# A change to a kernel

A Trainium2 kernel in raw Bass. Each change is traced through the code before it is run; then its result is given, and at the end why.

## The inputs

From the reference program:

~~~python
kernel_name = 'mk_macaron_d2_jaxref_r8_d0eea1'
~~~

The reference program's inputs, by name, type and shape:

~~~text
L0_attn_hidden_states: float32 [16, 512, 128]
L0_attn_Wq: float32 [128, 128]
L0_attn_bq: float32 [128]
L0_attn_Wk: float32 [128, 128]
L0_attn_bk: float32 [128]
L0_attn_Wv: float32 [128, 128]
L0_attn_bv: float32 [128]
L0_attn_Wo: float32 [128, 128]
L0_attn_bo: float32 [128]
L0_attn_ln_w: float32 [128]
L0_attn_ln_b: float32 [128]
L0_ffn_W: float32 [128, 128]
L0_ffn_b: float32 [128]
L0_ffn_V_r: float32 [128, 32]
L0_ffn_C: float32 [128, 32]
L1_attn_Wq: float32 [128, 128]
L1_attn_bq: float32 [128]
L1_attn_Wk: float32 [128, 128]
L1_attn_bk: float32 [128]
L1_attn_Wv: float32 [128, 128]
L1_attn_bv: float32 [128]
L1_attn_Wo: float32 [128, 128]
L1_attn_bo: float32 [128]
L1_attn_src_blocks: int32 [3]
L1_attn_tgt_blocks: int32 [3]
L1_ffn_gate_w: float32 [8, 128]
L1_ffn_w1: float32 [8, 128, 128]
L1_ffn_w2: float32 [8, 128, 128]
L1_ffn_w3: float32 [8, 128, 128]
L1_ffn_w1s: float32 [1, 128, 128]
L1_ffn_w2s: float32 [1, 128, 128]
L1_ffn_w3s: float32 [1, 128, 128]
~~~

## The kernel

This version passes the check below. Parts that the changes do not touch are left out, as marked.

~~~python
from contextlib import ExitStack
import numpy as np
import concourse.bass as bass
from concourse import mybir
F32 = mybir.dt.float32
F32R = mybir.dt.float32r
I32 = mybir.dt.int32
U32 = mybir.dt.uint32
ALU = mybir.AluOpType
ACT = mybir.ActivationFunctionType
AX_X = mybir.AxisListType.X
P = 128
NB = 16
S = 512
TC = S // P
NH = 16
HD = P // NH
NG = 4
ROWS = 32
NE = 8
PAIRS = 5
MASK_BLOCK = 64
NJ = S // MASK_BLOCK
TOKENS_OF_BLOCK = MASK_BLOCK // NH
EPS = 1e-5
RSQRT_GUESS = float(0x5F3759DF)
B_RING = 0
RING = 3
B_THIRD = 3
B_UT = 4
B_TP = 5
B_SIDE = 6
ADD0 = 3 * HD
def signals(nc, ctx, prefix, names):
    return {n: ctx.enter_context(nc.semaphore(f"{prefix}_{n}")) for n in names.split()}
W_FIRST = 2 * NG
WINDOWS = 3 * NG
MAX_AT = {2: (0, 0), 3: (0, 1), 4: (0, 2), 5: (0, 3),
          6: (1, 0), 7: (1, 1), 8: (1, 2), 9: (1, 3)}
SLOTS = 16
QUADS = 3
AT_PV, AT_SUMS, AT_TURN, AT_DIVIDE, AT_STATE, AT_QUERY = 1, 2, 4, 5, 7, 8
AT_ROWS_IN, AT_ROWS, AT_ROWS_OUT = 0, 11, 12
SPLIT = 6
LN_STEPS = 4
INV_STEPS = 6
GATE_STEPS = 4
STACK_STEPS = 2
class Side:
    def __init__(self, steps):
        self.steps, self.reached = steps, set()
    def step(self):
        mark = next(self.steps, DONE)
        if mark:
            self.reached.add(mark)
    def slot(self, held):
        if not (held and HOLD in self.reached):
            self.step()
    def run_to(self, mark):
        while not {mark, DONE} & self.reached:
            self.step()
SECOND_MADE, HOLD, DONE = "second made", "hold", "done"
def idle(n):
    for _ in range(n):
        yield
FFN_SIGNALS = "ln_ready xt_psum xt_ready y_ready xb_ready y_added"
MOE_SIGNALS = ("ln_ready xt_psum xt_ready xt_hi_ready xt_split logits_ready shifted exped gates_ready gu_ready tanh_ready "
               "h_ready ht_ready ht_copied down_ready added")
PRE_SIGNALS = ("x1_ready ln_ready xt_psum xt_ready qkv_psum v_ready hi_ready extra_ready dup_ready lo_ready "
               "op_psum op_act op_dve res_ready")
OUT_SIGNALS = "ot_psum ot_ready y_ready"
WIN_SIGNALS = ("st_ready exp_done pv_done ut_copied sm_ready sm_read tp_full tp_read state_ready qt_ready "
               "mx_ready qm_ready o0_ready")
class Plan:
    def __init__(self, parts):
        self.active = [w for w in range(WINDOWS) if ("first" if w < W_FIRST else "second") in parts]
        self.maxes = [w for w in MAX_AT if ("first", "second")[MAX_AT[w][0]] in parts]
        self.ring = []
        for w in range(WINDOWS):
            for u in range(SLOTS):
                if w in self.active:
                    self.ring.append(("st", w, u))
                if w in self.maxes:
                    self.ring.append(("sm", w, u))
        self.place = {unit: i for i, unit in enumerate(self.ring)}
    def rank(self, w):
        return sum(v < w for v in self.active)
    def max_rank(self, w):
        return sum(v < w for v in self.maxes)
    def number(self, unit):
        kind, w, i = unit
        return SLOTS * (self.rank(w) if kind == "st" else self.max_rank(w)) + i
    def bank(self, unit):
        return B_RING + self.place[unit] % RING
    def last_in_bank(self, unit):
        i = self.place[unit]
        return self.ring[i - RING] if i >= RING else None
def build(nc, x, ffn_wT, ffn_vT, ffn_cT, ffn_b, wqkv0, bqkv0, wo0, bo0, lnw, lnb,
          wqkv1, bqkv1, wo1, bo1, src, tgt, gateT, w13, w2, ident, consts, out):
    with ExitStack() as ctx:
        def sb(name, shape, dt=F32):
            return ctx.enter_context(nc.sbuf_tensor(name, shape, dt))
        ps = ctx.enter_context(nc.psum_tensor("ps", [P, 8, 512], F32))
# ... lines 104 to 124 left out
        maskb = sb("maskb", [P, NJ])
        x_next = sb("x_next", [P, TC, P])
        x_a = sb("x_a", [P, TC, P])
        x_b = sb("x_b", [P, TC, P])
        x_c = sb("x_c", [P, TC, P])
        R = sb("R", [P, TC, P])
        xn = sb("xn", [P, TC, P])
        xT = sb("xT", [P, S])
        O = [sb(f"O{i}", [P, TC, P]) for i in range(2)]
        stats = sb("stats", [P, TC, 6])
        mv = sb("mv", [P, TC, 2])
        rs_v = sb("rs_v", [P, P])
        rs_y = sb("rs_y", [P, P])
        rs_t = sb("rs_t", [P, P])
        stack = sb("stack", [P, TC * NH, ROWS])
        qstack = sb("qstack", [P, TC * NG, ROWS])
        extra = sb("extra", [P, 4, NJ])
        kpad = [sb(f"kpad{i}", [P, NH, S], F32R) for i in range(2)]
        qT = [sb(f"qT{i}", [P, NG * S], F32R) for i in range(2)]
        v_sb = [sb(f"v_sb{i}", [P, TC, NH, ROWS]) for i in range(2)]
        vT_all = sb("vT_all", [P, NG * S])
# ... lines 146 to 162 left out
        first = sb("first", [P, TC, NE])
# ... lines 164 to 167 left out
        loaded = ctx.enter_context(nc.semaphore("loaded"))
        zeroed = ctx.enter_context(nc.semaphore("zeroed"))
        prep = ctx.enter_context(nc.semaphore("prep"))
        weff_psum = ctx.enter_context(nc.semaphore("weff_psum"))
# ... lines 172 to 181 left out
        with nc.Block() as setup:
            @setup.sync
            def _(sp):
                for dst, source in loads:
                    sp.dma_start(dst, source).then_inc(loaded, 16)
                sp.wait_ge(loaded, 16 * len(loads))
            @setup.gpsimd
            def _(pool):
                zero = [extra[:], kpad[0][:].bitcast(F32), kpad[1][:].bitcast(F32), v_sb[0][:], qstack[:], mx[:],
                        gate[:], x_next[:], x_a[:], x_b[:], O[0][:], O[1][:]]
                for t in zero:
                    nc.gpsimd.memset(t, 0.0).then_inc(zeroed, 1)
                pool.wait_ge(zeroed, len(zero))
                nc.gpsimd.memset(extra[:, 0, 0:1], 1.0).then_inc(zeroed, 1)
                nc.gpsimd.memset(v_sb[0][:, :, :, HD:HD + 1], 1.0).then_inc(zeroed, 1)
                nc.gpsimd.memset(gate[:, :, NE:NE + 1], 1.0).then_inc(zeroed, 1)
            @setup.tensor
            def _(pe):
                pe.wait_ge(loaded, 16 * len(loads))
                nc.tensor.matmul(ps[:, B_SIDE, 0:P], vT[:], cT[:], start=True, stop=True).then_inc(weff_psum, 1)
            @setup.vector
            def _(dve):
                n = [0]
                def link(ins):
                    n[0] += 1
                    ins.then_inc(prep, 1)
                    dve.wait_ge(prep, n[0])
                dve.wait_ge(loaded, 16 * len(loads))
                dve.wait_ge(weff_psum, 1)
                link(nc.vector.tensor_tensor(weff[:], ps[:, B_SIDE, 0:P], weff[:], ALU.add))
                link(nc.vector.tensor_copy(w13_hi[:], w13_sb))
                link(nc.vector.tensor_tensor(w13_lo[:], w13_sb, w13_hi[:].bitcast(F32), ALU.subtract))
                link(nc.vector.tensor_scalar(weff[:], weff[:], 0.5, None, ALU.mult))
                link(nc.vector.tensor_scalar(bffn[:], bffn[:], 0.5, None, ALU.mult))
                scale = float(HD) ** -0.5
                link(nc.vector.tensor_scalar(wqkv[1][:, 0:P], wqkv[1][:, 0:P], scale, None, ALU.mult))
                link(nc.vector.tensor_scalar(bqkv[1][:, 0:P], bqkv[1][:, 0:P], scale, None, ALU.mult))
                link(nc.vector.tensor_copy(pairs_f[:], pairs_i[:]))
                own = con[:, 3 * NJ:3 * NJ + 1]
                for r in range(3):
                    link(nc.vector.tensor_scalar(hit[:, r, :], con[:, 2 * NJ:3 * NJ], pairs_f[:, 1, r:r + 1], None,
                                                 ALU.is_equal))
                    link(nc.vector.tensor_scalar(pairs_f[:, 0, r:r + 1], pairs_f[:, 0, r:r + 1], own, None,
                                                 ALU.is_equal))
                    link(nc.vector.tensor_scalar(hit[:, r, :], hit[:, r, :], pairs_f[:, 0, r:r + 1], None, ALU.mult))
                    link(nc.vector.tensor_tensor(maskb[:], con[:, 0:NJ] if r == 0 else maskb[:], hit[:, r, :],
                                                 ALU.max))
                link(nc.vector.tensor_scalar(maskb[:], maskb[:], -1.0, 1e9, ALU.add, ALU.mult))
                dve.wait_ge(zeroed, 1)
                link(nc.vector.tensor_copy(extra[:, 2, :], con[:, NJ:2 * NJ]))
                link(nc.vector.tensor_copy(extra[:, 3, :], maskb[:]))
        moved = ctx.enter_context(nc.semaphore("moved"))
        x_loaded = ctx.enter_context(nc.semaphore("x_loaded"))
        stored = ctx.enter_context(nc.semaphore("stored"))
        dve_step = ctx.enter_context(nc.semaphore("dve_step"))
        pool_step = ctx.enter_context(nc.semaphore("pool_step"))
        ffn = [signals(nc, ctx, f"ffn{k}", FFN_SIGNALS) for k in range(2)]
        moe = [signals(nc, ctx, f"moe{k}", MOE_SIGNALS) for k in range(2)]
        pre = [signals(nc, ctx, f"pre{k}", PRE_SIGNALS) for k in range(2)]
        res = [signals(nc, ctx, f"out{k}", OUT_SIGNALS) for k in range(2)]
        win = signals(nc, ctx, "win", WIN_SIGNALS)
        turn_seen = ctx.enter_context(nc.semaphore("turn_seen"))
        turn_begun = ctx.enter_context(nc.semaphore("turn_begun"))
        turn_end = ctx.enter_context(nc.semaphore("turn_end"))
        turn_go = ctx.enter_context(nc.semaphore("turn_go"))
# ... lines 247 to 250 left out
        KINDS = ("kq", "kqv")
        UNITS = [(tc, ep) for tc in range(TC) for ep in range(PAIRS)]
        def experts_of(ep):
            return 2 if ep < PAIRS - 1 else 1
        def unit_bank(n):
            return ps[:, (B_SIDE, B_SIDE + 1, B_THIRD)[n % 3], :]
        def bank_blocks(a, n):
            if a == 0:
                return [stack[:, tc * NH + NG * n:tc * NH + NG * n + NG, :] for tc in range(TC)]
            return [stack[:, NG * c:NG * c + NG, :] for c in range(4 * n, 4 * n + 4)]
        def token_view(a):
            if a == 0:
                return stack[:].rearrange("p (c h) e -> p c h e", c=TC)
            return stack[:].rearrange("p (h c) e -> p c h e", c=TC)
        def all_kinds(a):
            return "".join(NG * k for k in KINDS[a] + "w" * a)
        def copies(a, n, part):
            return all_kinds(a)[n] == "k" or n % 2 == part
        def copied(a, n, part):
            return sum(copies(a, i, part) for i in range(n))
        def operand_copies(a, n, part):
# ... lines 272 to 274 left out
            if kind == "k":
                pairs = []
                for j in range(2 * part, 2 * part + 2):
                    rows = slice(ROWS * j, ROWS * (j + 1))
                    if a == 0:
                        pairs.append((kpad[0][rows, NG * j + g, :], bank[rows, :]))
                    else:
                        dst = kpad[1][rows, NG * j:NG * j + NG, :].rearrange("r h (t c) -> r c (h t)", c=NH)
                        pairs.append((dst[:, 4 * g:4 * g + 4, :], by_four[rows, :, :]))
# ... lines 284 to 286 left out
            if a == 0:
                return [(qT[0][:, g * S:(g + 1) * S], bank)]
            dst = (qT[1] if kind == "q" else vT_all)[:].rearrange("p (x c) -> p c x", c=NH)
            return [(dst[:, 4 * g:4 * g + 4, :], by_four)]
        FULL = frozenset(("next", "first", "second", "last"))
        def turns(eng, turn):
            turn(-1, frozenset(("next",)))
            turn(0, frozenset(("next", "first")))
            turn(1, FULL - {"last"})
            with eng.Fori(2, NB) as b:
                turn(b, FULL)
            turn(NB, frozenset(("second", "last")))
            turn(NB + 1, frozenset(("last",)))
        def run_turn(parts, slot_work, start_second, dense, experts, prelude, output):
            def steps():
                if "second" in parts:
                    yield from experts(0)
                    yield from prelude(1)
                    yield SECOND_MADE
                if "last" in parts:
                    yield from output(1)
                    yield from experts(1)
                if "next" in parts:
                    yield from dense(0)
                if "first" in parts:
                    yield HOLD
                    yield from output(0)
                    yield from dense(1)
                if "next" in parts:
                    yield from prelude(0)
            plan = Plan(parts)
            side = Side(steps())
            for w in range(WINDOWS + 1):
                if w == SPLIT and "second" in parts:
                    side.run_to(SECOND_MADE)
                    start_second()
                for u in range(SLOTS if w < WINDOWS else AT_DIVIDE + 1):
                    slot_work(plan, w, u)
                    if plan.active:
                        side.slot((w, u) <= (W_FIRST, AT_DIVIDE))
            side.run_to(DONE)
        block = ctx.enter_context(nc.Block())
        @block.sync
        def _(sp):
            def turn(b, parts):
                if "next" in parts:
                    sp.dma_start(x_next[:], x_dram[(b + 1) % NB]).then_inc(x_loaded, 16)
                if "last" in parts:
                    sp.wait_ge(moe[1]["added"], len(UNITS))
                    sp.dma_start(out_dram[b - 2], x_c[:]).then_inc(stored, 16)
                    sp.wait_ge(stored, 16)
                sp.wait_ge(turn_end, (b + 2) * 4)
                sp.sem_inc(turn_seen, 1)
                for s in cleared:
                    sp.sem_clear(s)
                sp.sem_inc(turn_go, 1)
            turns(sp, turn)
        @block.tensor
        def _(pe):
            def turn_chunks(source, bank):
                for tc in range(TC):
                    ins = nc.tensor.transpose(ps[:, bank, tc * P:(tc + 1) * P], source[:, tc, :], id_sb[:])
                return ins
            def project(weight, width, bank):
                for tc in range(TC):
                    ins = nc.tensor.matmul(ps[:, bank, tc * width:(tc + 1) * width], xT[:, tc * P:(tc + 1) * P],
                                           weight, start=True, stop=True)
                return ins
            def dense(k):
                s = ffn[k]
                yield from idle(LN_STEPS)
                pe.wait_ge(s["ln_ready"], TC)
                turn_chunks(xn, B_SIDE).then_inc(s["xt_psum"], 1)
                yield
                pe.wait_ge(s["xt_ready"], 1)
                project(weff[:], P, B_SIDE + 1).then_inc(s["y_ready"], 1)
                yield
                yield
            def output(a):
                s = res[a]
                if a == 0:
                    pe.wait_ge(win["o0_ready"], 1)
                    pe.wait_ge(ffn[0]["y_added"], 1)
                turn_chunks(O[a], B_SIDE).then_inc(s["ot_psum"], 1)
                yield
                pe.wait_ge(s["ot_ready"], 1)
                project(wo[a][:], P, B_SIDE + 1).then_inc(s["y_ready"], 1)
                yield
                yield
            def prelude(a):
                s = pre[a]
                yield from idle((1 if a else 2) * LN_STEPS)
                pe.wait_ge(s["ln_ready"], TC)
                turn_chunks(xn, B_SIDE).then_inc(s["xt_psum"], 1)
                yield
                pe.wait_ge(s["xt_ready"], 1)
                for tc in range(TC):
                    if tc >= 2:
                        pe.wait_ge(s["v_ready"], tc - 1)
                    nc.tensor.matmul(ps[:, B_SIDE + tc % 2, 0:3 * P], xT[:, tc * P:(tc + 1) * P], wqkv[a][:],
                                     start=True, stop=True).then_inc(s["qkv_psum"], 1)
                    yield
                yield
                if a == 0:
                    yield from idle(INV_STEPS)
                def fill(n, blocks):
                    if n >= 2:
                        pe.wait_ge(s["op_act"], copied(a, n - 1, 0))
                        pe.wait_ge(s["op_dve"], copied(a, n - 1, 1))
                    for i, t in enumerate(blocks):
                        ins = nc.tensor.transpose(ps[:, B_SIDE + n % 2, i * P:(i + 1) * P], t, id_sb[:])
                    ins.then_inc(s["op_psum"], 1)
                for i, kind in enumerate(KINDS[a]):
                    yield from idle(STACK_STEPS)
                    if kind == "v":
                        pe.wait_ge(s["extra_ready"], i + 1)
                        pe.wait_ge(s["lo_ready"], i + 1)
                    else:
                        pe.wait_ge(s["v_ready"], TC)
                        pe.wait_ge(s["lo_ready"], i + 1)
                        pe.wait_ge(s["dup_ready"], i + 1)
                        pe.wait_ge(s["extra_ready"], i + 1)
                    for n in range(NG):
                        fill(NG * i + n, bank_blocks(a, n))
                        yield
                    yield
                if a == 1:
                    pe.wait_ge(s["op_act"], copied(a, 3 * NG, 0))
                    pe.wait_ge(s["op_dve"], copied(a, 3 * NG, 1))
                    for g in range(NG):
                        fill(3 * NG + g, [vT_all[:, g * S + kc * P:g * S + (kc + 1) * P] for kc in range(TC)])
                        yield
                    yield
                    pe.wait_ge(s["op_act"], copied(1, 4 * NG, 0))
                    pe.wait_ge(s["op_dve"], copied(1, 4 * NG, 1))
            def experts(k):
                s = moe[k]
                yield from idle(LN_STEPS)
                pe.wait_ge(s["ln_ready"], TC)
                turn_chunks(xn, B_SIDE).then_inc(s["xt_psum"], 1)
                yield
                pe.wait_ge(s["xt_ready"], 1)
                project(gate_sb[:], NE, B_SIDE + 1).then_inc(s["logits_ready"], 1)
                yield from idle(2 + GATE_STEPS)
                pe.wait_ge(s["gates_ready"], 1)
                pe.wait_ge(s["xt_split"], 1)
                yield
                for n in range(len(UNITS) + 2):
                    if n >= 2:
                        m = n - 2
                        pe.wait_ge(s["ht_copied"], m + 1)
                        ep = UNITS[m][1]
                        for i in range(experts_of(ep)):
                            ins = nc.tensor.matmul(unit_bank(m)[:, 2 * P:3 * P], hT[m % 2][:, i * P:(i + 1) * P],
                                                   w2_sb[:, 2 * ep + i, :], start=(i == 0),
                                                   stop=(i == experts_of(ep) - 1))
                        ins.then_inc(s["down_ready"], 1)
                    if n < len(UNITS):
                        tc, ep = UNITS[n]
                        cols = 2 * P * experts_of(ep)
                        if n >= 3:
                            pe.wait_ge(s["added"], n - 2)
                        hi, lo = (t[:, tc * P:(tc + 1) * P] for t in (xT_hi, xT_lo))
                        w_hi, w_lo = (t[:, 4 * P * ep:4 * P * ep + cols] for t in (w13_hi, w13_lo))
                        nc.tensor.matmul(unit_bank(n)[:, 0:cols], hi, w_hi, start=True, stop=False)
                        nc.tensor.matmul(unit_bank(n)[:, 0:cols], hi, w_lo, start=False, stop=False)
                        nc.tensor.matmul(unit_bank(n)[:, 0:cols], lo, w_hi,
                                         start=False, stop=True).then_inc(s["gu_ready"], 1)
                    yield
                    if 1 <= n <= len(UNITS):
                        m = n - 1
                        pe.wait_ge(s["h_ready"], m + 1)
                        for i in range(experts_of(UNITS[m][1])):
                            ins = nc.tensor.transpose(unit_bank(m)[:, i * P:(i + 1) * P],
                                                      hb[m % 2][:, i * P:(i + 1) * P], id_sb[:])
                        ins.then_inc(s["ht_ready"], 1)
                    yield
            def tp_fill(plan, blocks):
                if tp_n[0]:
                    pe.wait_ge(win["tp_read"], tp_n[0])
                for i, t in enumerate(blocks):
                    ins = nc.tensor.transpose(ps[:, B_TP, i * P:(i + 1) * P], t, id_sb[:])
                tp_n[0] += 1
                ins.then_inc(win["tp_full"], 1)
            def ring_wait(plan, unit):
                last = plan.last_in_bank(unit)
                if last:
                    pe.wait_ge(win["exp_done" if last[0] == "st" else "sm_read"], plan.number(last) + 1)
            def values(plan, w, kc):
                a, n = int(w >= W_FIRST), TC * plan.rank(w) + kc
                pe.wait_ge(win["exp_done"], NG * (n + 1))
                if kc == 0 and plan.rank(w):
                    pe.wait_ge(win["ut_copied"], plan.rank(w))
                for j in range(NG):
                    ins = nc.tensor.matmul(ps[ROWS * j:ROWS * (j + 1), B_UT, :],
                                           v_sb[a][:, kc, NG * (w % NG) + j, :], probs[:, n % QUADS, j, :],
                                           start=(kc == 0), stop=(kc == TC - 1))
                ins.then_inc(win["pv_done"], 1)
# ... lines 485 to 517 left out
            tp_n = [0]
            def turn(b, parts):
                tp_n[0] = 0
                run_turn(parts, slot_work, lambda: None, dense, experts, prelude, output)
                pe.drain().then_inc(turn_end, 1)
                pe.wait_ge(turn_go, b + 2)
                pe.sem_inc(turn_begun, 1)
            turns(pe, turn)
        @block.scalar
        def _(act):
            def copy_T(s, psum="xt_psum", ready="xt_ready"):
                act.wait_ge(s[psum], 1)
                nc.scalar.activation(xT[:], ps[:, B_SIDE, :], ACT.Copy).then_inc(s[ready], 1)
            def move(dst, source):
                moves[0] += 1
                nc.scalar.activation(dst[:], source[:], ACT.Copy).then_inc(moved, 1)
                act.wait_ge(moved, moves[0])
            def move_to_last():
                if "last" in now[0]:
                    act.wait_ge(stored, 16)
                act.wait_ge(pre[1]["res_ready"], 1)
                move(x_c, x_b)
            def dense(k):
                yield from idle(LN_STEPS)
                copy_T(ffn[k])
                yield
                yield
                yield
            def output(a):
                if a == 0 and "second" in now[0]:
                    move_to_last()
                copy_T(res[a], "ot_psum", "ot_ready")
                yield
                yield
                yield
            def prelude(a):
                s = pre[a]
                yield from idle(LN_STEPS)
                if a == 0 and "first" in now[0]:
                    act.wait_ge(ffn[1]["y_added"], 1)
                    move(x_b, x_a)
                yield from idle(0 if a else LN_STEPS)
                if a == 0:
                    act.wait_ge(s["xt_psum"], 1)
                    nc.scalar.activation(xT[:], ps[:, B_SIDE, :], ACT.Identity, bias=lnb_sb[:],
                                         scale=lnw_sb[:]).then_inc(s["xt_ready"], 1)
                else:
                    copy_T(s)
                yield
                yield from idle(5 if a else 5 + INV_STEPS)
                if a == 0:
                    act.wait_ge(s["res_ready"], 1)
                    move(x_a, x_next)
                for n, kind in enumerate(all_kinds(a)):
                    if n % NG == 0 and kind != "w":
                        yield from idle(STACK_STEPS)
                    if n % NG == 0:
                        yield
                    if copies(a, n, 0):
                        act.wait_ge(s["op_psum"], n + 1)
                        for dst, source in operand_copies(a, n, 0):
                            ins = nc.scalar.activation(dst, source, ACT.Copy)
                        ins.then_inc(s["op_act"], 1)
                    yield
            def experts(k):
                s = moe[k]
                yield from idle(LN_STEPS)
                copy_T(s)
                yield from idle(3)
                act.wait_ge(s["shifted"], 1)
                nc.scalar.activation(el[:], el[:], ACT.Exp).then_inc(s["exped"], 1)
                yield from idle(GATE_STEPS)
                act.wait_ge(s["gates_ready"], 1)
                yield
                for n in range(len(UNITS) + 2):
                    if n < len(UNITS):
                        tc, ep = UNITS[n]
                        act.wait_ge(s["gu_ready"], n + 1)
                        for i in range(experts_of(ep)):
                            e = 2 * ep + i
                            ins = nc.scalar.activation(th[n % 2][:, i * P:(i + 1) * P],
                                                       unit_bank(n)[:, 2 * P * i:2 * P * i + P],
                                                       ACT.Tanh, scale=gate_half[:, tc, e:e + 1])
                        ins.then_inc(s["tanh_ready"], 1)
                    yield
                    if 1 <= n <= len(UNITS):
                        m = n - 1
                        cols = P * experts_of(UNITS[m][1])
                        act.wait_ge(s["ht_ready"], m + 1)
                        nc.scalar.activation(hT[m % 2][:, 0:cols], unit_bank(m)[:, 0:cols],
                                             ACT.Copy).then_inc(s["ht_copied"], 1)
                    yield
            def slot_work(plan, w, u):
                if w in plan.active:
                    n = SLOTS * plan.rank(w) + u
                    quad = n // NG
                    if u % NG == 0 and quad >= QUADS:
                        act.wait_ge(win["pv_done"], quad - QUADS + 1)
                    act.wait_ge(win["st_ready"], n + 1)
                    nc.scalar.activation(probs[:, quad % QUADS, u % NG, :], ps[:, plan.bank(("st", w, u)), :],
                                         ACT.Exp).then_inc(win["exp_done"], 1)
            moves, now = [0], [None]
            def turn(b, parts):
                moves[0], now[0] = 0, parts
                run_turn(parts, slot_work, lambda: None, dense, experts, prelude, output)
                if "second" in parts and "first" not in parts:
                    move_to_last()
                act.drain().then_inc(turn_end, 1)
                act.wait_ge(turn_go, b + 2)
                act.sem_inc(turn_begun, 1)
            turns(act, turn)
        @block.vector
        def _(dve):
            steps = [0]
            def link(ins):
                steps[0] += 1
                ins.then_inc(dve_step, 1)
                dve.wait_ge(dve_step, steps[0])
            def rsqrt(v, y, t):
                link(nc.vector.tensor_scalar(y.bitcast(I32), v.bitcast(I32), -0.5, RSQRT_GUESS, ALU.mult, ALU.add))
                for i in range(3):
                    if i:
                        yield
                    link(nc.vector.scalar_tensor_tensor(out=t, in0=y, scalar=-0.5, in1=y, op0=ALU.mult,
                                                        op1=ALU.mult))
                    link(nc.vector.tensor_tensor(t, t, v, ALU.mult))
                    link(nc.vector.scalar_tensor_tensor(out=y, in0=t, scalar=1.5, in1=y, op0=ALU.add, op1=ALU.mult))
            def layernorm(src_tile, dst_tile, ready, v, y, t):
                for tc in range(TC):
                    ins = nc.vector.bn_stats(stats[:, tc, :], src_tile[:, tc, :])
                link(ins)
                for tc in range(TC):
                    ins = nc.vector.bn_aggr(mv[:, tc, :], stats[:, tc, :])
                link(ins)
                link(nc.vector.tensor_scalar(v, mv[:, :, 1], EPS, None, ALU.add))
                yield
                yield from rsqrt(v, y, t)
                for tc in range(TC):
                    nc.vector.tensor_scalar(dst_tile[:, tc, :], src_tile[:, tc, :], mv[:, tc, 0:1], y[:, tc:tc + 1],
                                            ALU.subtract, ALU.mult).then_inc(ready, 1)
                yield
            rs = (rs_v[:, 0:TC], rs_y[:, 0:TC], rs_t[:, 0:TC])
            def add_output(s, X):
                dve.wait_ge(s["y_ready"], 1)
                link(nc.vector.tensor_tensor(X[:].rearrange("p c d -> p (c d)"), ps[:, B_SIDE + 1, :],
                                             X[:].rearrange("p c d -> p (c d)"), ALU.add))
            def dense(k):
                X = (x_next, x_a)[k]
                if k == 0:
                    dve.wait_ge(x_loaded, 16)
                yield from layernorm(X, xn, ffn[k]["ln_ready"], *rs)
                yield
                yield
                dve.wait_ge(ffn[k]["xb_ready"], 1)
                add_output(ffn[k], X)
                dve.sem_inc(ffn[k]["y_added"], 1)
                yield
            def output(a):
                yield
                yield
                add_output(res[a], (x_a, x_c)[a])
                yield
            def prelude(a):
                s = pre[a]
                X = (x_next, x_b)[a]
                if a == 0:
                    yield from layernorm(X, R, s["x1_ready"], *rs)
                    dve.wait_ge(s["x1_ready"], TC)
                    yield from layernorm(R, xn, s["ln_ready"], *rs)
                else:
                    yield from layernorm(X, xn, s["ln_ready"], *rs)
                yield
                yield
                for tc in range(TC):
                    bank = ps[:, B_SIDE + tc % 2, :]
                    dve.wait_ge(s["qkv_psum"], tc + 1)
                    nc.vector.tensor_tensor(qkv[:, tc, :], bank[:, 0:2 * P], bqkv[a][:, 0:2 * P], ALU.add)
                    dst = v_sb[0][:, tc, :, 0:HD] if a == 0 else \
                        squares[:, tc, 0:P].rearrange("p (h d) -> p h d", d=HD)
                    nc.vector.tensor_tensor(dst, bank[:, 2 * P:3 * P].rearrange("p (h d) -> p h d", d=HD),
# ... lines 698 to 701 left out
                if a == 0:
                    link(nc.vector.tensor_tensor(squares, qkv, qkv, ALU.mult))
                    link(nc.vector.tensor_reduce(rs_v[:].rearrange("p (c h) -> p c h", c=TC),
                                                 squares.rearrange("p c (h d) -> p c h d", d=HD), AX_X, ALU.add))
                    yield
# ... lines 707 to 715 left out
                for n, kind in enumerate(all_kinds(a)):
                    i = n // NG
                    if n % NG == 0 and kind != "w":
                        if i:
                            dve.wait_ge(s["op_psum"], NG * i)
                        if kind == "v":
                            nc.vector.tensor_copy(view[:, :, :, 0:HD], squares[:, :, 0:P].rearrange(
                                "p c (h d) -> p c h d", d=HD)).then_inc(s["lo_ready"], 1)
                        else:
                            off = P if kind == "k" else 0
                            source = qkv[:, :, off:off + P].rearrange("p c (h d) -> p c h d", d=HD)
                            lo = HD if kind == "k" else 2 * HD
                            nc.vector.tensor_copy(view[:, :, :, 0:HD].bitcast(F32R), source).then_inc(s["hi_ready"], 1)
                            dve.wait_ge(s["hi_ready"], i + 1)
                            nc.vector.tensor_tensor(view[:, :, :, lo:lo + HD].bitcast(F32R), source,
                                                    view[:, :, :, 0:HD], ALU.subtract).then_inc(s["lo_ready"], 1)
                        yield from idle(STACK_STEPS)
                    if n % NG == 0:
                        yield
                    if copies(a, n, 1):
                        dve.wait_ge(s["op_psum"], n + 1)
                        for dst, source in operand_copies(a, n, 1):
                            ins = nc.vector.tensor_copy(dst, source)
                        ins.then_inc(s["op_dve"], 1)
                    yield
            def experts(k):
                s = moe[k]
                X = (x_b, x_c)[k]
                yield from layernorm(X, xn, s["ln_ready"], *rs)
                yield
                dve.wait_ge(s["xt_ready"], 1)
                nc.vector.tensor_copy(xT_hi[:], xT[:]).then_inc(s["xt_hi_ready"], 1)
                yield
                dve.wait_ge(s["logits_ready"], 1)
                logits = ps[:, B_SIDE + 1, 0:TC * NE].rearrange("p (c e) -> p c e", e=NE)
                link(nc.vector.tensor_reduce(lmax[:], logits, AX_X, ALU.max))
                nc.vector.tensor_tensor(el[:], logits, lmax[:].unsqueeze(2).to_broadcast([P, TC, NE]),
                                        ALU.subtract).then_inc(s["shifted"], 1)
                yield
                dve.wait_ge(s["xt_hi_ready"], 1)
                nc.vector.tensor_tensor(xT_lo[:], xT[:], xT_hi[:].bitcast(F32), ALU.subtract).then_inc(s["xt_split"], 1)
                yield
                dve.wait_ge(s["exped"], 1)
                link(nc.vector.tensor_reduce(lmax[:], el[:], AX_X, ALU.add))
                link(nc.vector.reciprocal(lmax[:], lmax[:]))
# ... lines 761 to 771 left out
                for tc in range(TC):
                    for i, dst in enumerate((first, second)):
                        ins = nc.vector.tensor_scalar(dst[:, tc, :], numbers, idxf[:, tc, i:i + 1], top[:, tc, i:i + 1],
                                                      ALU.is_equal, ALU.mult)
                link(ins)
                yield
                link(nc.vector.tensor_tensor(gate[:, :, 0:NE], first[:], second[:], ALU.add))
                link(nc.vector.tensor_scalar(gate_half[:], gate[:], 0.5, None, ALU.mult))
                nc.vector.tensor_tensor(gate_sq[:], gate_half[:], gate[:], ALU.mult).then_inc(s["gates_ready"], 1)
                dve.wait_ge(s["gates_ready"], 1)
                yield
                for n in range(len(UNITS) + 2):
                    yield
                    if n >= 2:
                        m = n - 2
                        tc = UNITS[m][0]
                        dve.wait_ge(s["down_ready"], m + 1)
                        if m:
                            dve.wait_ge(s["added"], m)
                        nc.vector.scalar_tensor_tensor(out=X[:, tc, :], in0=unit_bank(m)[:, 2 * P:3 * P], scalar=0.5,
                                                       in1=X[:, tc, :], op0=ALU.mult,
                                                       op1=ALU.add).then_inc(s["added"], 1)
                    if n < len(UNITS):
                        tc, ep = UNITS[n]
                        count = experts_of(ep)
                        gu = unit_bank(n)[:, 0:2 * P * count].rearrange("p (e x) -> p e x", e=count)
                        dve.wait_ge(s["tanh_ready"], n + 1)
                        link(nc.vector.scalar_tensor_tensor(
                            out=th[n % 2][:, 0:P * count].rearrange("p (e x) -> p e x", e=count),
                            in0=th[n % 2][:, 0:P * count].rearrange("p (e x) -> p e x", e=count),
                            scalar=1.0, in1=gu[:, :, 0:P], op0=ALU.add, op1=ALU.mult))
                        for i in range(count):
                            e = 2 * ep + i
                            ins = nc.vector.scalar_tensor_tensor(out=hb[n % 2][:, i * P:(i + 1) * P],
                                                                 in0=th[n % 2][:, i * P:(i + 1) * P],
                                                                 scalar=gate_sq[:, tc, e:e + 1], in1=gu[:, i, P:2 * P],
                                                                 op0=ALU.mult, op1=ALU.mult)
                        ins.then_inc(s["h_ready"], 1)
                    if n == len(UNITS) + 1:
                        dve.wait_ge(s["added"], len(UNITS))
                    yield
            bank_tp = ps[:, B_TP, :].rearrange("p (x e) -> p x e", e=ROWS)
            tp_n = [0]
            def tp_wait():
                tp_n[0] += 1
                dve.wait_ge(win["tp_full"], tp_n[0])
# ... lines 818 to 869 left out
            def start_second():
                dve.wait_ge(pre[1]["op_act"], copied(1, len(all_kinds(1)), 0))
            def turn(b, parts):
                steps[0] = tp_n[0] = 0
                run_turn(parts, slot_work, start_second, dense, experts, prelude, output)
                dve.drain().then_inc(turn_end, 1)
                dve.wait_ge(turn_go, b + 2)
                dve.sem_inc(turn_begun, 1)
            turns(dve, turn)
        @block.gpsimd
        def _(pool):
            def wide(tile):
                return tile[:].unsqueeze(1).to_broadcast([P, TC, P])
            def dense(k):
                yield from idle(LN_STEPS)
                X = (x_next, x_a)[k]
                pool.wait_ge(ffn[k]["ln_ready"], TC)
                nc.gpsimd.tensor_tensor(X[:], X[:], wide(bffn), ALU.add).then_inc(ffn[k]["xb_ready"], 1)
                yield
                yield
                yield
            def output(a):
                yield
                yield
                yield
            def experts(k):
                yield from idle(LN_STEPS + 5 + GATE_STEPS + 2 * (len(UNITS) + 2) - 1)
            def prelude(a):
                s = pre[a]
                X = (x_next, x_b)[a]
                yield from idle((1 if a else 2) * LN_STEPS)
                if a == 0:
                    pool.wait_ge(s["x1_ready"], TC)
                    nc.gpsimd.tensor_tensor(X[:], X[:], R[:], ALU.add).then_inc(pool_step, 1)
                    pool.wait_ge(pool_step, 1)
                else:
                    pool.wait_ge(s["ln_ready"], TC)
                nc.gpsimd.tensor_tensor(X[:], X[:], wide(bo[a]), ALU.add).then_inc(s["res_ready"], 1)
                yield
                yield from idle(5 if a else 5 + INV_STEPS)
                for i, kind in enumerate(KINDS[a]):
                    if i:
                        pool.wait_ge(s["op_psum"], NG * i)
                    if kind == "v":
                        nc.gpsimd.memset(stack[:, :, HD:HD + 1], 1.0).then_inc(s["extra_ready"], 1)
                    else:
                        columns = extra[:, 2 * a + i, :].unsqueeze(1).to_broadcast([P, TC * NH, NJ])
                        nc.gpsimd.tensor_copy(stack[:, :, ADD0:ROWS], columns).then_inc(s["extra_ready"], 1)
                        off = 2 * HD if kind == "k" else HD
                        pool.wait_ge(s["hi_ready"], i + 1)
                        nc.gpsimd.tensor_copy(stack[:, :, off:off + HD], stack[:, :, 0:HD]).then_inc(s["dup_ready"], 1)
                    yield from idle(STACK_STEPS + NG + 1)
                if a == 1:
                    yield from idle(NG + 1)
            def turn(b, parts):
                run_turn(parts, lambda plan, w, u: None, lambda: None, dense, experts, prelude, output)
                pool.drain().then_inc(turn_end, 1)
                pool.wait_ge(turn_go, b + 2)
                pool.sem_inc(turn_begun, 1)
            turns(pool, turn)
def kernel(**inputs):
# ... lines 931 to 933 left out
    def cat(*ws):
        return np.ascontiguousarray(np.concatenate(ws, axis=-1))
# ... lines 936 to 942 left out
    consts = np.concatenate([static, own[:, None] == blocks, np.tile(blocks, (P, 1)), own[:, None]], 1)
# ... lines 944 to 959 left out
    args = {k: nc.dram_tensor(f"in_{k}", v.shape, mybir.dt.from_np(v.dtype), kind="ExternalInput").ap()
            for k, v in arrays.items()}
    shape = arrays["x"].shape
    args["out"] = nc.dram_tensor("out_0", shape, F32, kind="ExternalOutput").ap()
# ... lines 964 to 967 left out
~~~

## The check

Each version is built for the chip and then run in the instruction-level simulator with its race detector on. The run must end, and the outputs must be finite and agree with the reference within bounds. A version can fail by a data race, a semaphore race, a deadlock, NaN or inf, wrong values, a read of memory that it has not written, or a refusal by the build. The simulator fills memory that was never written with NaN and refuses most reads of bytes that still belong to an earlier tile.

## Change 1, to the kernel above

~~~diff
--- before.py
+++ after.py
@@ -64,8 +64,8 @@
     for _ in range(n):
         yield
 FFN_SIGNALS = "ln_ready xt_psum xt_ready y_ready xb_ready y_added"
-MOE_SIGNALS = ("ln_ready xt_psum xt_ready xt_hi_ready xt_split logits_ready shifted exped gates_ready gu_ready tanh_ready "
-               "h_ready ht_ready ht_copied down_ready added")
+MOE_SIGNALS = ("ln_ready xt_psum xt_ready xt_hi_ready xt_split logits_ready shifted exped gates_ready gu_ready "
+               "tanh_ready h_ready ht_ready ht_copied down_ready added")
 PRE_SIGNALS = ("x1_ready ln_ready xt_psum xt_ready qkv_psum v_ready hi_ready extra_ready dup_ready lo_ready "
                "op_psum op_act op_dve res_ready")
 OUT_SIGNALS = "ot_psum ot_ready y_ready"
@@ -133,6 +133,9 @@
         O = [sb(f"O{i}", [P, TC, P]) for i in range(2)]
         stats = sb("stats", [P, TC, 6])
         mv = sb("mv", [P, TC, 2])
+        early_stats = sb("early_stats", [P, TC, 6])
+        early_mv = sb("early_mv", [P, TC, 2])
+        early_rs = sb("early_rs", [P, 3, TC])
         rs_v = sb("rs_v", [P, P])
         rs_y = sb("rs_y", [P, P])
         rs_t = sb("rs_t", [P, P])
@@ -300,20 +303,20 @@
         def run_turn(parts, slot_work, start_second, dense, experts, prelude, output):
             def steps():
                 if "second" in parts:
-                    yield from experts(0)
-                    yield from prelude(1)
+                    yield from experts(0, False)
+                    yield from prelude(1, False)
                     yield SECOND_MADE
                 if "last" in parts:
-                    yield from output(1)
-                    yield from experts(1)
+                    yield from output(1, False)
+                    yield from experts(1, "next" in parts)
                 if "next" in parts:
-                    yield from dense(0)
+                    yield from dense(0, "last" in parts)
                 if "first" in parts:
                     yield HOLD
-                    yield from output(0)
-                    yield from dense(1)
+                    yield from output(0, "next" in parts)
+                    yield from dense(1, False)
                 if "next" in parts:
-                    yield from prelude(0)
+                    yield from prelude(0, "first" in parts)
             plan = Plan(parts)
             side = Side(steps())
             for w in range(WINDOWS + 1):
@@ -352,17 +355,20 @@
                     ins = nc.tensor.matmul(ps[:, bank, tc * width:(tc + 1) * width], xT[:, tc * P:(tc + 1) * P],
                                            weight, start=True, stop=True)
                 return ins
-            def dense(k):
+            def dense(k, early):
                 s = ffn[k]
-                yield from idle(LN_STEPS)
+                if early:
+                    pe.wait_ge(moe[1]["added"], len(UNITS))
+                else:
+                    yield from idle(LN_STEPS)
                 pe.wait_ge(s["ln_ready"], TC)
-                turn_chunks(xn, B_SIDE).then_inc(s["xt_psum"], 1)
+                turn_chunks(R if k == 0 else xn, B_SIDE).then_inc(s["xt_psum"], 1)
                 yield
                 pe.wait_ge(s["xt_ready"], 1)
                 project(weff[:], P, B_SIDE + 1).then_inc(s["y_ready"], 1)
                 yield
                 yield
-            def output(a):
+            def output(a, early):
                 s = res[a]
                 if a == 0:
                     pe.wait_ge(win["o0_ready"], 1)
@@ -373,9 +379,9 @@
                 project(wo[a][:], P, B_SIDE + 1).then_inc(s["y_ready"], 1)
                 yield
                 yield
-            def prelude(a):
+            def prelude(a, early):
                 s = pre[a]
-                yield from idle((1 if a else 2) * LN_STEPS)
+                yield from idle((1 if a or early else 2) * LN_STEPS)
                 pe.wait_ge(s["ln_ready"], TC)
                 turn_chunks(xn, B_SIDE).then_inc(s["xt_psum"], 1)
                 yield
@@ -419,7 +425,7 @@
                     yield
                     pe.wait_ge(s["op_act"], copied(1, 4 * NG, 0))
                     pe.wait_ge(s["op_dve"], copied(1, 4 * NG, 1))
-            def experts(k):
+            def experts(k, early):
                 s = moe[k]
                 yield from idle(LN_STEPS)
                 pe.wait_ge(s["ln_ready"], TC)
@@ -537,26 +543,26 @@
                     act.wait_ge(stored, 16)
                 act.wait_ge(pre[1]["res_ready"], 1)
                 move(x_c, x_b)
-            def dense(k):
-                yield from idle(LN_STEPS)
+            def dense(k, early):
+                yield from idle(0 if early else LN_STEPS)
                 copy_T(ffn[k])
                 yield
                 yield
                 yield
-            def output(a):
+            def output(a, early):
                 if a == 0 and "second" in now[0]:
                     move_to_last()
                 copy_T(res[a], "ot_psum", "ot_ready")
                 yield
                 yield
                 yield
-            def prelude(a):
+            def prelude(a, early):
                 s = pre[a]
-                yield from idle(LN_STEPS)
+                yield from idle((1 if a or early else 2) * LN_STEPS - 1)
                 if a == 0 and "first" in now[0]:
                     act.wait_ge(ffn[1]["y_added"], 1)
                     move(x_b, x_a)
-                yield from idle(0 if a else LN_STEPS)
+                yield
                 if a == 0:
                     act.wait_ge(s["xt_psum"], 1)
                     nc.scalar.activation(xT[:], ps[:, B_SIDE, :], ACT.Identity, bias=lnb_sb[:],
@@ -579,7 +585,7 @@
                             ins = nc.scalar.activation(dst, source, ACT.Copy)
                         ins.then_inc(s["op_act"], 1)
                     yield
-            def experts(k):
+            def experts(k, early):
                 s = moe[k]
                 yield from idle(LN_STEPS)
                 copy_T(s)
@@ -642,7 +648,7 @@
                                                         op1=ALU.mult))
                     link(nc.vector.tensor_tensor(t, t, v, ALU.mult))
                     link(nc.vector.scalar_tensor_tensor(out=y, in0=t, scalar=1.5, in1=y, op0=ALU.add, op1=ALU.mult))
-            def layernorm(src_tile, dst_tile, ready, v, y, t):
+            def layernorm(src_tile, dst_tile, ready, stats, mv, v, y, t):
                 for tc in range(TC):
                     ins = nc.vector.bn_stats(stats[:, tc, :], src_tile[:, tc, :])
                 link(ins)
@@ -656,32 +662,47 @@
                     nc.vector.tensor_scalar(dst_tile[:, tc, :], src_tile[:, tc, :], mv[:, tc, 0:1], y[:, tc:tc + 1],
                                             ALU.subtract, ALU.mult).then_inc(ready, 1)
                 yield
-            rs = (rs_v[:, 0:TC], rs_y[:, 0:TC], rs_t[:, 0:TC])
+            rs = (stats, mv, rs_v[:, 0:TC], rs_y[:, 0:TC], rs_t[:, 0:TC])
+            rs_early = (early_stats, early_mv, early_rs[:, 0, :], early_rs[:, 1, :], early_rs[:, 2, :])
+            along = [iter(())]
+            def norm_next():
+                dve.wait_ge(x_loaded, 16)
+                yield from layernorm(x_next, R, ffn[0]["ln_ready"], *rs_early)
             def add_output(s, X):
                 dve.wait_ge(s["y_ready"], 1)
                 link(nc.vector.tensor_tensor(X[:].rearrange("p c d -> p (c d)"), ps[:, B_SIDE + 1, :],
                                              X[:].rearrange("p c d -> p (c d)"), ALU.add))
-            def dense(k):
+            def dense(k, early):
                 X = (x_next, x_a)[k]
-                if k == 0:
-                    dve.wait_ge(x_loaded, 16)
-                yield from layernorm(X, xn, ffn[k]["ln_ready"], *rs)
+                if k == 1:
+                    yield from layernorm(X, xn, ffn[1]["ln_ready"], *rs)
+                    next(along[0], None)
+                elif not early:
+                    yield from norm_next()
                 yield
                 yield
                 dve.wait_ge(ffn[k]["xb_ready"], 1)
                 add_output(ffn[k], X)
                 dve.sem_inc(ffn[k]["y_added"], 1)
                 yield
-            def output(a):
-                yield
+            def output(a, early):
+                if early:
+                    along[0] = layernorm(x_next, R, pre[0]["x1_ready"], *rs_early)
+                    next(along[0])
+                yield
+                if early:
+                    next(along[0])
                 yield
                 add_output(res[a], (x_a, x_c)[a])
-                yield
-            def prelude(a):
+                if early:
+                    next(along[0])
+                yield
+            def prelude(a, early):
                 s = pre[a]
                 X = (x_next, x_b)[a]
                 if a == 0:
-                    yield from layernorm(X, R, s["x1_ready"], *rs)
+                    if not early:
+                        yield from layernorm(X, R, s["x1_ready"], *rs)
                     dve.wait_ge(s["x1_ready"], TC)
                     yield from layernorm(R, xn, s["ln_ready"], *rs)
                 else:
@@ -738,7 +759,7 @@
                             ins = nc.vector.tensor_copy(dst, source)
                         ins.then_inc(s["op_dve"], 1)
                     yield
-            def experts(k):
+            def experts(k, early):
                 s = moe[k]
                 X = (x_b, x_c)[k]
                 yield from layernorm(X, xn, s["ln_ready"], *rs)
@@ -780,7 +801,10 @@
                 nc.vector.tensor_tensor(gate_sq[:], gate_half[:], gate[:], ALU.mult).then_inc(s["gates_ready"], 1)
                 dve.wait_ge(s["gates_ready"], 1)
                 yield
+                along[0] = norm_next() if early else iter(())
                 for n in range(len(UNITS) + 2):
+                    if n < LN_STEPS:
+                        next(along[0], None)
                     yield
                     if n >= 2:
                         m = n - 2
@@ -880,24 +904,24 @@
         def _(pool):
             def wide(tile):
                 return tile[:].unsqueeze(1).to_broadcast([P, TC, P])
-            def dense(k):
-                yield from idle(LN_STEPS)
+            def dense(k, early):
+                yield from idle(0 if early else LN_STEPS)
                 X = (x_next, x_a)[k]
                 pool.wait_ge(ffn[k]["ln_ready"], TC)
                 nc.gpsimd.tensor_tensor(X[:], X[:], wide(bffn), ALU.add).then_inc(ffn[k]["xb_ready"], 1)
                 yield
                 yield
                 yield
-            def output(a):
-                yield
-                yield
-                yield
-            def experts(k):
+            def output(a, early):
+                yield
+                yield
+                yield
+            def experts(k, early):
                 yield from idle(LN_STEPS + 5 + GATE_STEPS + 2 * (len(UNITS) + 2) - 1)
-            def prelude(a):
+            def prelude(a, early):
                 s = pre[a]
                 X = (x_next, x_b)[a]
-                yield from idle((1 if a else 2) * LN_STEPS)
+                yield from idle((1 if a or early else 2) * LN_STEPS)
                 if a == 0:
                     pool.wait_ge(s["x1_ready"], TC)
                     nc.gpsimd.tensor_tensor(X[:], X[:], R[:], ALU.add).then_inc(pool_step, 1)
~~~

### Trace

1. Hunks in order.
- `MOE_SIGNALS` is re-wrapped with the same names.
- New SBUF tiles `early_stats` [P,4,6], `early_mv` [P,4,2] and `early_rs` [P,3,4] add 96+32+48 = 176 bytes per partition.
- `steps()` passes an `early` flag.
- PE: `dense` waits on `moe[1]["added"]` when early, and transposes `R` when k is 0. `prelude` idles less when early.
- ACT: idles in `dense` and `prelude` change.
- DVE: `layernorm` takes stats and mv. `norm_next` and `along` run a norm of `x_next` into `R` beside `experts(1)`, and another beside `output(0)` and `dense(1)`.
- Pool: idles follow.

2. Do the flags pair up in every turn?
- Turn -1 {next}: `dense(0, False)`, `prelude(0, False)`.
- Turn 0 {next, first}: `dense(0, False)`, `output(0, True)`, `prelude(0, True)`.
- Turn 1: the same, plus `experts(0, False)`.
- Full turn: `experts(1, True)`, `dense(0, True)`, `output(0, True)`, `prelude(0, True)`.
- Turns NB and NB+1: `experts(1, False)` and no dense.

Each skipped norm has a matching early one.

3. Does the early norm finish? `layernorm` yields after v, twice inside `rsqrt` (i=1, i=2) and after the normalise, so there are four segments. In `experts(1)`, `if n < LN_STEPS: next(along[0], None)` runs at n = 0, 1, 2, 3, and the fourth call emits the four `ln_ready` increments. In `output(0)` there are three `next` calls, and `dense(1)` makes the fourth after its own norm, emitting four `x1_ready` increments. The bare `next` calls meet only yields 1 to 3, so no StopIteration arises. In the last two turns `iter(())` with default None is harmless.

4. Do the step counts agree across engines?
- `dense(0)` early: PE 3, ACT 0+3, DVE 3, Pool 3. Not early: 7 each.
- `output`: 3 each.
- `dense(1)`: DVE 4+3, the others 4+3; the added `next` does not yield to the schedule.
- The norm part of `prelude(0)`, early: PE 4, DVE 4, Pool 4, ACT 3+1. Not early: PE 8, DVE 4+4, Pool 8, ACT 7+1.
- The norm part of `prelude(1)`: ACT 3+1, the others 4.
- `experts` gains no yield on DVE.

Thus `SECOND_MADE` and `HOLD` fall on the same step on all engines.

5. Can the early `dense(0)` deadlock? PE step 1 waits `added` >= 20. DVE issues the twentieth add at n=21, before its last experts yield, hence a step earlier. `ln_ready` came at n=3. ACT step 1 waits `xt_psum` from PE step 1; PE step 2 waits `xt_ready`; Pool step 1 gives `xb_ready`; DVE step 3 waits `xb_ready` and `y_ready`. Every wait points to an earlier step or to an acyclic chain within one step. `x_loaded` comes from a DMA issued at the turn's start by a queue that waits on nothing before it. `HOLD` is now reached four steps sooner in a full turn; the hold only delays side work until (W_FIRST, AT_DIVIDE).

6. Are the PSUM banks safe when PE goes without idles? `turn_chunks` writes B_SIDE and `project` writes B_SIDE+1. Unit 18 uses `unit_bank` 18 % 3 = 0, B_SIDE; unit 19 uses B_SIDE+1. Their last reader is the DVE add, complete at `added` = 20. ACT's reads of those banks precede `ht_copied`, which precedes the down matmuls. The line `pe.wait_ge(moe[1]["added"], len(UNITS))` closes the collision that the Trainium skill's PSUM page warns of.

7. Is `xT` overwritten while read? ACT's `copy_T(ffn[0])` writes it after `xt_psum`, which PE raises after `added` = 20. DVE's reads for `xT_hi` and `xT_lo` come before `gates_ready`, and the expert chain waits on `xt_split`. PE's gate projection was consumed through `logits_ready`. Ordered.

8. Who touches `R`?
- Early write in `experts(1)`: the previous readers were Pool's `X + R` and the DVE norm of the preceding turn, behind `drain`, `turn_end` and `turn_go`.
- PE's transposes of `R` wait `ln_ready` = 4.
- The second write to `R` (fourth segment, in `dense(1)`): PE's transposes preceded `ffn[0]["y_ready"]`, which DVE waited on in `add_output`.
- In turn -1 the `prelude` norm stands behind the same `y_ready`.
- Later readers wait `x1_ready` = 4: DVE explicitly, and Pool by `pool.wait_ge(s["x1_ready"], TC)`.

No printed line uses `R` elsewhere; the left-out tile lines and `slot_work` lines are not judged.

9. Is `x_next` stable? The first early norm reads it after `x_loaded` 16. Pool adds the bias only after `ln_ready` = 4, when all four normalising reads completed. DVE's `add_output` waits `xb_ready` and is linked, so the second norm in `output(0)` reads the finished x_next + FFN sum. Pool next writes it after `x1_ready` = 4. ACT copies it into `x_a` after `res_ready`. The value entering norm 2 is the same as before the change.

10. Do the interleaved norms share scratch? The `output(0)` norm lies open across the whole `dense(1)` norm, which uses `stats`, `mv` and the `rs_*` slices. The early norm uses only the `early_*` tiles, so its y and mean survive to segment four. The `experts(1)` norm likewise completes before `dense(0)`.

Write after read on `early_mv` and `early_rs`: the normalise of the first norm raised `ln_ready`, Pool waited on it, and DVE waited on `xb_ready` before starting the second. Across turns the drain and `turn_go` order it. Inside each norm, `link` covers the read-after-write that the Trainium skill's VectorE page calls unsafe without a wait.

11. `xn` reuse: `dense(1)` overwrites `xn` after the PE transposes of `experts(1)` or, in turn 1, of `prelude(1)`; both were consumed through semaphore chains that DVE waited on. `prelude(0)` overwrites it after `ffn[1]["y_ready"]`, which follows PE's transposes. In turn 0 no reader precedes `dense(1)` in the turn.

12. ACT `move(x_b, x_a)` now sits one step before the transpose copy and still waits `ffn[1]["y_added"]`, given in an earlier step. `x_b` was already copied out by `move_to_last` on the same engine, with `moved` waited. `x_a` is rewritten only after `res_ready`, later in ACT order.

13. Semaphores: no new name. `ln_ready`, `x1_ready` and `added` keep one incrementing engine and final counts of 4, 4 and 20, and each new wait is at the final count. The clear at turn end follows all drains. The `cleared` list is left out, but the set of names to clear has not grown.

14. Legality and space: the operands are fp32 SBUF views starting at partition 0. `early_rs[:, 1, :]` is [P,4] contiguous and bitcasts like `rs_y[:, 0:TC]`; the transpose of `R` has the same shape and dtype as `xn`. Growth is 176 bytes; the total cannot be formed with the tile lines left out.

15. Forecast: no fault found. The riskiest new access is PE's early write to B_SIDE behind the experts, closed by the wait for `added` = 20; next is the rewrite of `R`, closed by `y_ready` and `x1_ready`. What remains open is SBUF room and any left-out alias of `R`. A pass is expected.

Verdict before the run: it passes the check (chance of passing: 87 in 100).

### Result

The version passed the check.

## Why change 1 passed

A near version failed with a data race:

~~~text
PsumBankConflict: PSUM bank conflict (core 0): PE WRITE(ps) and the earlier DVE READ(ps) both use PSUM bank 7, partitions 0-31, and nothing orders them: the earlier instruction is DVE instruction #1377 and engine PE is only synchronized with DVE instructions through #1376.
[cut]
~~~

From that version to this one:

~~~diff
--- before.py
+++ after.py
@@ -358,5 +358,8 @@
             def dense(k, early):
                 s = ffn[k]
-                yield from idle(0 if early else LN_STEPS)
+                if early:
+                    pe.wait_ge(moe[1]["added"], len(UNITS))
+                else:
+                    yield from idle(LN_STEPS)
                 pe.wait_ge(s["ln_ready"], TC)
                 turn_chunks(R if k == 0 else xn, B_SIDE).then_inc(s["xt_psum"], 1)
~~~

The weakest place is PE's early `dense(0)`. Without early norms, `ln_ready` reached 4 on DVE after every expert add, because `layernorm` followed `experts(1)` on that engine; the wait on `ln_ready` therefore also covered those adds. The change runs the norm inside the expert loop: `next(along[0], None)` at n = 0 to 3 raises `ln_ready` to 4 while the last add comes at n = 21. So `ln_ready` no longer orders the last adds' reads of those banks.

Unit 18 sits in B_SIDE (bank 6), unit 19 in B_SIDE+1 (bank 7). `turn_chunks` writes bank 6 and `project` writes bank 7. The kept line is `pe.wait_ge(moe[1]["added"], len(UNITS))`: the twentieth increment comes from the last add.

The near version had only `idle(0 if early else LN_STEPS)`. Its message reports a PE write and a DVE read in bank 7, with PE synchronized only through #1376. The pair is likely `project` against the add of unit 19 (#1377); the message does not name the lines. What ordered #1376 may lie in the left-out `slot_work`.

The deciding rule is on the Trainium skill's PSUM page: two engines on the same bank and quadrant must be ordered. The message reports the lack of that order. The near version on a chip: not run.

The trace in hindsight. Step 6 decided it: units 18 and 19 recount to banks 6 and 7, their last reader is the DVE add, and the wait for `added` = 20 closes both. Step 5 placed `ln_ready` at n = 3 and the last add at n = 21, which is why that wait is needed. The result settles the doubts left open in steps 8 and 14: SBUF has room for the 176 bytes, and no left-out line broke the use of `R` in the simulated run. Step 13 rested partly on the left-out `cleared` list, and step 8 on left-out tile and `slot_work` lines.

To carry over. When a producer's work is moved earlier, list what its old semaphore also ordered by position; here `ln_ready` had covered the experts' last PSUM reads, and a separate wait on `added` had to take over before PE reused those banks.
